# Decoder layer with linear attention, quantised MLP, softmax attention and expert mixture

A Trainium2 kernel in raw Bass, and a series of changes to it. Each change is traced through the code, then its result is given.

The kernel handles 64 tiles of 128 rows as 16 groups of four, in three phases: linear self-attention, a quantised feed-forward, then softmax attention over `ctx` with an expert mixture. Every engine walks a phase through `pipeline`, which peels the first and last steps and loops over the rest, and counting semaphores order all work between engines. For the softmax scores, `k_exp[0]` and `k_exp[1]` alternate by group and hold each key head in its own rows with zeros elsewhere. DMAs from SP fill the rows of heads 0 to 4 over cleared memory and raise `kexp_loaded`, while Pool's `spread_k` writes heads 5 to 7 whole, masked by `half_mask`, and raises `kexp_ready`. The tensor engine's `scores` waits for both, and its `s_done` lets the buffer be refilled two groups later.

## The inputs

The reference program's inputs, by name, type and shape:

~~~text
x: float32 [128, 64, 128]
ctx_1024: float32 [128, 64, 128]
mask_BxS2_ik0: int32 [128, 64]
L0_attn_ln1_g: float32 [128]
L0_attn_ln1_b: float32 [128]
L0_attn_wq: float32 [128, 128]
L0_attn_wk: float32 [128, 128]
L0_attn_wv: float32 [128, 128]
L0_attn_wo: float32 [128, 128]
L0_attn_ln2_g: float32 [128]
L0_attn_ln2_b: float32 [128]
L0_attn_w1: float32 [128, 512]
L0_attn_w2: float32 [512, 128]
L0_xattn_WQ: float32 [128, 128]
L0_xattn_WK: float32 [128, 128]
L0_xattn_WV: float32 [128, 128]
L0_xattn_WO: float32 [128, 128]
L0_ffn_cond: float32 [4, 512, 64]
L0_ffn_mask: float32 [4, 512]
L0_ffn_W_shared: float32 [128, 128]
L0_ffn_W_expert: float32 [128, 128]
L0_ffn_W_gate: float32 [128, 7]
L0_ffn_bias: float32 [128]
~~~

## The kernel

This version passes the check below. Parts that the changes do not touch are left out, as marked.

~~~python
from contextlib import ExitStack
import numpy as np
import concourse.bass as bass
from concourse import mybir
F32 = mybir.dt.float32
BF16 = mybir.dt.bfloat16
I32 = mybir.dt.int32
F32R = mybir.dt.float32r
ALU = mybir.AluOpType
ACT = mybir.ActivationFunctionType
AX = mybir.AxisListType
P = 128
B, S, D = 128, 64, 128
H = 16
DH = D // H
FF = 512
NF = FF // P
NT = B * S // P
TG = 4
NG = NT // TG
GW = TG * P
HV = DH + 1
HH = H // 2
FH = D // 2
HDMA = 5
KEXP = 4 * HH * TG * S
KDMA = 2 * HDMA * 16
NE = 7
TOPW = 8
EPS = 1e-5
DEN_EPS = 1e-6
LEVELS = 256
HALF = LEVELS // 2
QSTEP = 0.1
ROUND = 1.5 * 2.0 ** 23
NEG = -2.0 ** 32
LOWEST = -3.0e38
def decoder_layer(nc, x, ctx, mask, ln1_g, ln1_b, wq, wk, wv, wo, ln2_g, ln2_b, w1, w2,
                  xq, xk, xv, xo, w_shared_t, w_expert_t, w_gate, bias, out):
    es = ExitStack()
    def sb(name, shape, dt=F32):
        return es.enter_context(nc.sbuf_tensor(name, shape, dt))
    def pb(name, shape, dt=F32):
        return es.enter_context(nc.psum_tensor(name, shape, dt))
    def sem(name):
        return es.enter_context(nc.semaphore(name))
# ... lines 47 to 49 left out
    with es:
        X = sb("X", [P, NT, D])
# ... lines 52 to 56 left out
        w_xq = sb("w_xq", [P, D])
        w_xk = sb("w_xk", [P, D])
        w_xv = sb("w_xv", [P, D])
        w_xo = sb("w_xo", [P, D])
        w_moe = sb("w_moe", [P, 2 * D + NE])
        affine = sb("affine", [P, 4])
        bias_bc = sb("bias_bc", [P, D])
        mask_i = sb("mask_i", [P, NT], I32)
        row_scale = sb("row_scale", [P, NT])
        ident = sb("ident", [P, P])
        ident_bf = sb("ident_bf", [P, P], BF16)
        head_mask = sb("head_mask", [P, H, HV])
        half_mask = sb("half_mask", [P, HH])
        causal = sb("causal", [P, HH, S])
        causal_bf = sb("causal_bf", [P, HH * S], BF16)
        minus_half = sb("minus_half", [P, TG])
        minus_one = sb("minus_one", [P, TG])
        stats = sb("stats", [P, TG, 6])
        mv = [sb(f"mv{i}", [P, TG, 2]) for i in range(2)]
        veps = sb("veps", [P, TG])
        rstd = [sb(f"rstd{i}", [P, TG]) for i in range(2)]
        negm = sb("negm", [P, TG])
        offs = [sb(f"offs{i}", [P, TG]) for i in range(2)]
        stats_b = sb("stats_b", [P, TG, 6])
        mv_b = sb("mv_b", [P, TG, 2])
# ... lines 82 to 121 left out
        with ExitStack() as early_memory:
            X1 = early_memory.enter_context(nc.sbuf_tensor("X1", [P, NT, D], F32))
            arena = early_memory.enter_context(nc.sbuf_tensor("arena", [P, KEXP], F32))
# ... lines 125 to 142 left out
        def bank(i):
            return pair[i // 2][:, i % 2, :]
# ... lines 145 to 149 left out
        passed = {e.engine: sem(f"passed_{n}") for n, e in
                  (("act", nc.scalar), ("dve", nc.vector), ("pool", nc.gpsimd), ("sp", nc.sync))}
        class Norm:
            def __init__(self, name):
                self.stats, self.mv, self.eps, self.rstd, self.offs, self.done = (
                    sem(f"{name}_{n}") for n in ("stats", "mv", "eps", "rstd", "offs", "done"))
        ln1, ln2, ln_a, ln_b, ln_c = (Norm(n) for n in ("ln1", "ln2", "ln_a", "ln_b", "ln_c"))
        xn_xposed, hT_ready = sem("xn_xposed"), sem("hT_ready")
        q_done, kv_done = sem("q_done"), sem("kv_done")
# ... lines 159 to 163 left out
        att_xposed, attT_ready, proj_done = sem("att_xposed"), sem("attT_ready"), sem("proj_done")
        x1_ready, xs_ready = sem("x1_ready"), sem("xs_ready")
        h2_xposed, h2T_ready = sem("h2_xposed"), sem("h2T_ready")
        up_done, rnd_ready, lev_ready, gel_ready = (sem(n) for n in
            ("up_done", "rnd_ready", "lev_ready", "gel_ready"))
        low_ready = sem("low_ready")
        down_done, ysum_ready = sem("down_done"), sem("ysum_ready")
        y_copied, y_xposed, c_xposed, yT_ready, cT_ready = (sem(n) for n in
            ("y_copied", "y_xposed", "c_xposed", "yT_ready", "cT_ready"))
        xq_done, xk_done, qhigh_ready, qlow_ready, khigh_ready, klow_ready = (sem(n) for n in
            ("xq_done", "xk_done", "qhigh_ready", "qlow_ready", "khigh_ready", "klow_ready"))
        zeroed = sem("zeroed")
        kexp_ready = sem("kexp_ready")
        kexp_loaded = [sem(f"kexp_loaded{i}") for i in range(2)]
        xv_done, v2_ready = sem("xv_done"), sem("v2_ready")
        s_done, max_ready, sub_ready, exp_ready = (sem(n) for n in
            ("s_done", "max_ready", "sub_ready", "exp_ready"))
        p_xposed, pT_ready, pv_done = sem("p_xposed"), sem("pT_ready"), sem("pv_done")
        xrec_ready, xatt_ready, xatt_xposed, xattT_ready = (sem(n) for n in
            ("xrec_ready", "xatt_ready", "xatt_xposed", "xattT_ready"))
        xproj_done, y1_ready, y2_xposed, y2T_ready, y2b_ready = (sem(n) for n in
            ("xproj_done", "y1_ready", "y2_xposed", "y2T_ready", "y2b_ready"))
        moe_done, moe_ready = sem("moe_done"), sem("moe_ready")
        top_ready, topd_ready, tope_ready, gate_step, osum_ready = (sem(n) for n in
            ("top_ready", "topd_ready", "tope_ready", "gate_step", "osum_ready"))
        block = es.enter_context(nc.Block())
        def after(eng, semaphore, count):
            if not isinstance(count, int) or count > 0:
                eng.wait_ge(semaphore, count)
        def apart(eng):
            eng.sem_inc(passed[eng.engine])
        def early(s):
            return isinstance(s, int) and s < 0
        def next_phase(s):
            return s + 2 - NG if isinstance(s, int) and NG <= s + 2 < NG + 2 else None
        def pipeline(eng, step, first=-1, last=NG):
            for s in range(first, 2):
                step(s, s % 2)
            with eng.Fori(1, NG // 2 - 1) as i:
                step(i * 2, 0)
                step(i * 2 + 1, 1)
            for s in range(NG - 2, last + 1):
                step(s, s % 2)
        def exists(g):
            return not isinstance(g, int) or 0 <= g < NG
        def tiles(g):
            return bass.ds(g * TG, TG)
# ... lines 211 to 223 left out
        def ln_deviation(pool, ln, g, mv, veps, rstd):
            after(pool, ln.rstd, g)
            pool.wait_ge(ln.mv, g + 1)
            apart(pool)
            nc.gpsimd.tensor_scalar(veps[:, :], mv[:, :, 1], EPS, None, ALU.add).then_inc(ln.eps, 1)
            pool.wait_ge(ln.eps, g + 1)
            nc.gpsimd.tensor_tensor(rstd[:, :], veps[:, :], minus_half[:, :], ALU.pow)\
                .then_inc(ln.rstd, 1)
# ... lines 232 to 238 left out
        def ln_rows_act(act, ln, g, rows, outs, rstd, offs):
            act.wait_ge(ln.offs, g * 2 + 2)
            apart(act)
            for t in range(TG):
                last = nc.scalar.activation(outs(t), rows(t), ACT.Identity, bias=offs[:, t:t + 1],
                                            scale=rstd[:, t:t + 1])
            last.then_inc(ln.done, 1)
        def ln_rows(dve, ln, g, rows, outs, mv, rstd):
            dve.wait_ge(ln.rstd, g + 1)
            for t in range(TG):
                last = nc.vector.tensor_scalar(outs(t), rows(t), mv[:, t, 0:1], rstd[:, t:t + 1],
                                               ALU.subtract, ALU.mult)
            last.then_inc(ln.done, 1)
        weights1_sp = [(w_kv[:, 0:D], wk), (w_kv[:, D:2 * D], wv), (w_o[:, :], wo)]
        weights1_act = [(affine[:, 0:1], ln1_g), (affine[:, 1:2], ln1_b), (w_q[:, :], wq)]
# ... lines 254 to 260 left out
        ALL_WEIGHTS = 16 * len(weights)
        @block.sync
        def _(sp):
            def load_x(g, p):
                sp.dma_start(X[:, tiles(g), :], x_tiles[:, tiles(g), :]).then_inc(x_loaded[p], 16)
            def load_ctx(g, p):
                sp.dma_start(ctx_in[p][:, :, :], ctx_tiles[:, tiles(g), :])\
                    .then_inc(ctx_loaded[p], 16)
            def store(g):
                sp.wait_ge(ln_c.done, g + 1)
                sp.dma_start(out_tiles[:, tiles(g), :], X[:, tiles(g), :]).then_inc(out_stored, 16)
            load_x(0, 0)
# ... lines 273 to 277 left out
            with sp.Fori(1, NG // 2) as i:
                for p in range(2):
                    sp.wait_ge(x_loaded[p], i * 16)
                    load_x(i * 2 + p, p)
            load_ctx(0, 0)
            def spread_k(g, q):
                sp.wait_ge(klow_ready, g + 1)
                apart(sp)
                after(sp, s_done, g * TG - TG)
                if isinstance(g, int) and g < 2:
                    sp.wait_ge(zeroed, g + 1)
                for b in range(2):
                    for h in range(HDMA):
                        rows = slice(b * S + h * DH, b * S + (h + 1) * DH)
                        sp.dma_start(k_exp[q][rows, :, h, :].bitcast(F32),
                                     k_sb[rows, :, :].bitcast(F32)
                                     .rearrange("p c (a n) -> p (c a) n", a=2))\
                            .then_inc(kexp_loaded[q], 16)
            def phase3(s, p):
                if exists(s + 1):
                    spread_k(s + 1, 1 - p)
                if exists(s + 2):
                    after(sp, c_xposed, s + 1)
                    apart(sp)
                    load_ctx(s + 2, p)
                if exists(s - 2):
                    store(s - 2)
            pipeline(sp, phase3, last=NG + 1)
            sp.wait_ge(out_stored, 16 * NG)
        @block.gpsimd
        def _(pool):
            count = 0
            def const(op):
                nonlocal count
                count += 1
                op.then_inc(const_step, 1)
                pool.wait_ge(const_step, count)
            def deviation1(g, p):
                ln_deviation(pool, ln1, g, mv[p], veps, rstd[p])
                ln_offset(pool, ln1, g, mv[p], negm, rstd[p], offs[p])
            select = nc.gpsimd.affine_select
            nc.gpsimd.memset(minus_half[:, :], -0.5)
            nc.gpsimd.memset(minus_one[:, :], -1.0)
            const(nc.gpsimd.memset(ident[:, :], 0.0))
            const(select(out=ident[:, :], in_=ident[:, :], compare_op=ALU.not_equal, fill=1.0,
                         base=0, pattern=[[-1, P]], channel_multiplier=1))
            const(nc.gpsimd.memset(head_mask[:, :, :], 1.0))
            const(select(out=head_mask[:, :, :], in_=head_mask[:, :, :], compare_op=ALU.is_ge,
                         fill=0.0, base=0, pattern=[[-DH, H], [0, HV]], channel_multiplier=1))
            const(select(out=head_mask[:, :, :], in_=head_mask[:, :, :], compare_op=ALU.is_ge,
                         fill=0.0, base=DH - 1, pattern=[[DH, H], [0, HV]], channel_multiplier=-1))
            for i in range(2):
                const(nc.gpsimd.memset(v_ext[i][:, :, :, :], 0.0))
                for b in range(2):
                    half = v_ext[i][b * S:(b + 1) * S, :, b, :].rearrange("p t (h e) -> p t h e", e=HV)
                    const(nc.gpsimd.memset(half[:, :, :, DH:HV], 1.0))
                pool.sem_inc(const_ready)
                deviation1(i, i)
            const(nc.gpsimd.memset(causal[:, :, :], 0.0))
            const(nc.gpsimd.memset(half_mask[:, :], 1.0))
            for b in range(2):
                m = half_mask[b * S:(b + 1) * S, :]
                const(select(out=m, in_=m, compare_op=ALU.is_ge, fill=0.0, base=0,
                             pattern=[[-DH, HH]], channel_multiplier=1))
                const(select(out=m, in_=m, compare_op=ALU.is_ge, fill=0.0, base=DH - 1,
                             pattern=[[DH, HH]], channel_multiplier=-1))
                c = causal[b * S:(b + 1) * S, :, :]
                const(select(out=c, in_=c, compare_op=ALU.is_ge, fill=NEG, base=0,
                             pattern=[[0, HH], [-1, S]], channel_multiplier=1))
            for i in range(2):
                const(nc.gpsimd.memset(q_bd[i][:, :, :, :].bitcast(F32), 0.0))
                const(nc.gpsimd.memset(v2[i][:, :, :, :, :], 0.0))
                for h in range(2):
                    const(nc.gpsimd.memset(v2[i][h * S:(h + 1) * S, :, :, h, DH:HV], 1.0))
                const(nc.gpsimd.memset(moe_e[i][:, :, D + NE:], LOWEST))
            pool.sem_inc(const_ready)
            def phase1(s, p):
                if exists(s - 2):
                    r = s - 2
                    pool.wait_ge(x1_ready, r + 1)
                    nc.gpsimd.tensor_tensor(X[:, tiles(r), :], X[:, tiles(r), :],
                                            X1[:, tiles(r), :], ALU.add).then_inc(xs_ready, 1)
                if exists(s + 2) and not early(s):
                    deviation1(s + 2, p)
                if next_phase(s) is not None:
                    ln_deviation(pool, ln2, next_phase(s), mv[p], veps, rstd[p])
            def phase2(s, p):
                if exists(s + 2) and not early(s):
                    ln_deviation(pool, ln2, s + 2, mv[p], veps, rstd[p])
                if exists(s - 1):
                    after(pool, ln_a.done, s - 2)
                    ln_deviation(pool, ln_a, s - 1, mv_b, veps_b, rstd_b[1 - p])
                    ln_offset(pool, ln_a, s - 1, mv_b, negm_b, rstd_b[1 - p], offs_b[1 - p])
            def copy_y(g, p):
                pool.wait_ge(ln_a.done, g + 1)
                pool.wait_ge(h2_xposed, NG - 1 if isinstance(g, int) and g == 0 else NG)
                after(pool, y_xposed, g - 1)
                apart(pool)
                nc.gpsimd.tensor_copy(y_in[p][:, :, :], X[:, tiles(g), :]).then_inc(y_copied, 1)
            def spread_k(g, q, heads):
                for h in heads:
                    last = nc.gpsimd.tensor_scalar(
                        k_exp[q][:, :, h, :],
                        k_sb[:, :, :].bitcast(F32).rearrange("p c (a n) -> p (c a) n", a=2),
                        half_mask[:, h:h + 1], 0.0, ALU.mult, ALU.add)
                return last
            def zero(buffer, quarters):
                for c in quarters:
                    last = nc.gpsimd.memset(buffer[:, c, 0:HDMA, :].bitcast(F32), 0.0)
                return last
            def phase3(s, p):
                if exists(s + 2) and not early(s):
                    copy_y(s + 2, p)
                g, q = s + 1, 1 - p
                if exists(g):
                    pool.wait_ge(klow_ready, g + 1)
                    after(pool, s_done, g * TG - TG)
                    apart(pool)
                    spread_k(g, q, range(HDMA, HH - 1))
                if exists(s - 1):
                    ln_deviation(pool, ln_b, s - 1, mv_b, veps_b, rstd_b[0])
                if exists(g):
                    spread_k(g, q, range(HH - 1, HH)).then_inc(kexp_ready, 1)
                if exists(s - 1):
                    r = s - 1
                    pool.wait_ge(ln_b.done, r + 1)
                    after(pool, moe_ready, r * TG)
                    for t in range(TG):
                        last = nc.gpsimd.tensor_tensor(y2b[:, t, :], y2[:, t, :], bias_bc[:, :],
                                                       ALU.add)
                    last.then_inc(y2b_ready, 1)
                if exists(s - 2):
                    ln_deviation(pool, ln_c, s - 2, mv_c, veps_c, rstd_c)
            pipeline(pool, phase1, last=NG + 1)
            for s in range(2):
                phase2(s, s)
                last = zero(k_exp[0], range(2 * s, 2 * s + 2))
            last.then_inc(zeroed, 1)
            pipeline(pool, phase2, first=2, last=NG - 2)
            copy_y(0, 0)
            copy_y(1, 1)
            phase2(NG - 1, 1)
            pool.wait_ge(w_loaded, ALL_WEIGHTS)
            phase3(-1, 1)
            phase2(NG, 0)
            pool.wait_ge(ln2.done, NG)
            zero(k_exp[1], range(4)).then_inc(zeroed, 1)
            pool.wait_ge(ln_a.done, NG)
            pipeline(pool, phase3, first=0, last=NG + 1)
        @block.scalar
        def _(act):
            for dst, src in weights1_act:
                act.dma_start(dst, src).then_inc(w1_loaded, 16)
            nc.scalar.preload_act_table(ACT.Exp)
            def phase1(s, p):
                g, q, r = s + 1, 1 - p, s - 1
                if exists(g):
                    after(act, xn_xposed, g - 1)
                    ln_rows_act(act, ln1, g, lambda t: X[:, g * TG + t, :],
                                lambda t: xn[q][:, t, :], rstd[q], offs[q])
                    if isinstance(g, int) and g == 0:
                        act.wait_ge(w1_loaded, PHASE1_WEIGHTS)
                        act.wait_ge(const_ready, 2)
                    act.wait_ge(xn_xposed, g + 1)
                    after(act, q_done, g - 1)
                    nc.scalar.activation(hT[q][:, :], bank(0), ACT.Identity, bias=affine[:, 1:2],
                                         scale=affine[:, 0:1]).then_inc(hT_ready, 1)
                if exists(r):
                    act.wait_ge(att_xposed, r + 1)
                    after(act, proj_done, r)
                    nc.scalar.activation(attT[:, :], bank(4), ACT.Copy).then_inc(attT_ready, 1)
                if exists(g):
                    act.wait_ge(kv_done, g + 1)
                    after(act, phiq_ready, g - 1)
                    kv = pair[3][:, :, :].rearrange("p a (t c) -> p (a t) c", c=2 * D)
                    nc.scalar.activation(expqk[q][:, 1, :].rearrange("p (t d) -> p t d", d=D),
                                         kv[:, :, 0:D], ACT.Exp).then_inc(expk_ready, 1)
                    after(act, kvsum_done, g * TG - TG)
                    for b in range(2):
                        rows = slice(b * S, (b + 1) * S)
                        last = nc.scalar.activation(
                            v_ext[q][rows, :, b, :].rearrange("p t (h e) -> p t h e", e=HV)[:, :, :, 0:DH],
                            kv[rows, :, D:2 * D].rearrange("p t (h e) -> p t h e", e=DH), ACT.Copy)
                    last.then_inc(v_ready, 1)
                    act.wait_ge(q_done, g + 1)
                    nc.scalar.activation(expqk[q][:, 0, :], bank(1), ACT.Exp).then_inc(expq_ready, 1)
# ... lines 464 to 473 left out
            def phase2(s, p):
                g, q = s + 1, 1 - p
                if exists(s):
                    round_up(s, 0)
                    round_up(s, 1)
                    after(act, down_done, s - 1)
                    for f in range(2, NF):
                        round_up(s, f)
                        gelu(s, p, f - 2)
                if exists(s - 2):
                    o = s - 2
                    ln_rows_act(act, ln_a, o, lambda t: X[:, o * TG + t, :],
                                lambda t: X[:, o * TG + t, :], rstd_b[p], offs_b[p])
                if exists(g):
                    act.wait_ge(h2_xposed, g + 1)
                    after(act, up_done, g * NF - NF)
                    nc.scalar.activation(hT[q][:, :], bank(0), ACT.Identity, bias=affine[:, 3:4],
                                         scale=affine[:, 2:3]).then_inc(h2T_ready, 1)
                if exists(s):
                    gelu(s, p, NF - 2)
                    gelu(s, p, NF - 1)
            def probabilities(n, par):
                for half in range(2):
                    act.wait_ge(sub_ready, n * 2 + half + 1)
                    apart(act)
                    part = s_sub[par][:, 512 * half:512 * (half + 1)]
                    nc.scalar.activation(part, part, ACT.Exp, scale=row_scale[:, bass.ds(n, 1)])\
# ... lines 501 to 506 left out
            def phase3(s, p, slots=range(TG)):
                nxt, prev, q = s + 1, s - 1, 1 - p
                for t in slots:
                    if t == 0 and exists(nxt):
                        act.wait_ge(c_xposed, nxt + 1)
                        after(act, xv_done, nxt)
                        nc.scalar.activation(cT[:, :], bank(5), ACT.Copy).then_inc(cT_ready, 1)
                        act.wait_ge(y_xposed, nxt + 1)
                        after(act, xq_done, nxt)
                        nc.scalar.activation(yT[:, :], bank(4), ACT.Copy).then_inc(yT_ready, 1)
                    if exists(s):
                        copy_pT(s * TG + t, t % 2)
                    if t == 0 and exists(nxt):
                        act.wait_ge(xk_done, nxt + 1)
                        if exists(s):
                            act.wait_ge(kexp_ready, s + 1)
                            act.wait_ge(kexp_loaded[p], (s - p) * (KDMA // 2) + KDMA)
                        nc.scalar.activation(k_sb[:, 0, :], bank(5), ACT.Copy)\
                            .then_inc(khigh_ready, 1)
                    if t == 0 and exists(prev):
                        act.wait_ge(xatt_xposed, prev + 1)
                        after(act, xproj_done, prev)
                        nc.scalar.activation(attT[:, :], bank(6), ACT.Copy).then_inc(xattT_ready, 1)
                    if exists(s) if t < TG - 1 else exists(nxt):
                        probabilities(s * TG + t + 1, (t + 1) % 2)
                    if t == 1 and exists(nxt):
                        act.wait_ge(xq_done, nxt + 1)
                        after(act, s_done, nxt * TG - TG)
                        for b in range(2):
                            rows = slice(b * S, (b + 1) * S)
# ... lines 537 to 575 left out
        def _(dve):
# ... lines 577 to 583 left out
            def constants():
                dve.wait_ge(w_loaded, ALL_WEIGHTS)
                nc.vector.tensor_scalar(row_scale[:, :], mask_i[:, :], 0.0, float(DH) ** -0.5,
                                        ALU.is_equal, ALU.mult).then_inc(const_dve, 1)
                dve.wait_ge(const_ready, 3)
                nc.vector.tensor_copy(ident_bf[:, :], ident[:, :]).then_inc(const_dve, 1)
# ... lines 590 to 596 left out
            def kv_sum(n, t):
                dve.wait_ge(kvsum_done, n + 1)
                after(dve, num_done, n - 1)
                nc.vector.tensor_tensor(
                    kv_m[t % 2][:, :, :],
                    bank(2 + t % 2)[:, 0:2 * H * HV].rearrange("p (b c) -> p b c", b=2),
                    head_mask[:, :, :].rearrange("p h e -> p (h e)").unsqueeze(1)
                    .broadcast_to([P, 2, H * HV]), ALU.mult).then_inc(kvm_ready, 1)
            def attend(s, p, half):
                k = s * 2 + half
# ... lines 607 to 615 left out
                nc.vector.tensor_tensor(
                    att[p][:, 2 * half:2 * half + 2, :].rearrange("p t (h e) -> p (t h) e", e=DH),
                    src[:, :, 0:DH], rec[:, :].unsqueeze(2).broadcast_to([P, 2 * H, DH]),
                    ALU.mult).then_inc(att_ready, 1)
            def phase1(s, p):
                g, q, r = s + 1, 1 - p, s - 2
                if exists(s):
                    kv_sum(s * TG, 0)
                    kv_sum(s * TG + 1, 1)
                if exists(r):
                    dve.wait_ge(proj_done, r + 1)
                    nc.vector.tensor_tensor(X1[:, tiles(r), :], X[:, tiles(r), :],
                                            bank(4).rearrange("p (t d) -> p t d", d=D), ALU.add)\
                        .then_inc(x1_ready, 1)
                if exists(s + 2) and not early(s):
                    statistics1(s + 2, p)
                if next_phase(s) is not None:
                    statistics2(next_phase(s), p)
                if exists(s):
                    kv_sum(s * TG + 2, 2)
                    attend(s, p, 0)
                    kv_sum(s * TG + 3, 3)
                if exists(g):
                    dve.wait_ge(expk_ready, g + 1)
                    nc.vector.tensor_scalar(expqk[q][:, 1, :], expqk[q][:, 1, :], 1.0, None, ALU.min)\
                        .then_inc(mink_ready, 1)
                if exists(s):
                    attend(s, p, 1)
                if exists(g):
                    dve.wait_ge(mink_ready, g + 1)
                    dve.wait_ge(v_ready, g + 1)
                    kv = pair[3][:, :, :].rearrange("p a (t c) -> p (a t) c", c=2 * D)
                    nc.vector.scalar_tensor_tensor(
                        phi_k[q][:, :, :], kv[:, :, 0:D], 1.0,
                        expqk[q][:, 1, :].rearrange("p (t d) -> p t d", d=D), ALU.add, ALU.max)\
                        .then_inc(phik_ready, 1)
                    dve.wait_ge(expq_ready, g + 1)
                    nc.vector.tensor_scalar(expqk[q][:, 0, :], expqk[q][:, 0, :], 1.0, None, ALU.min)\
                        .then_inc(minq_ready, 1)
                    dve.wait_ge(minq_ready, g + 1)
                    after(dve, num_done, g * TG - TG)
                    nc.vector.scalar_tensor_tensor(phi_q[q][:, :], bank(1), 1.0, expqk[q][:, 0, :],
                                                   ALU.add, ALU.max).then_inc(phiq_ready, 1)
            def quantise(k, f):
                dve.wait_ge(rnd_ready, k + 1)
# ... lines 661 to 666 left out
            def phase2(s, p):
                g, q, r = s + 1, 1 - p, s - 1
                if exists(s):
                    for f in range(NF // 2):
                        quantise(s * NF + f, f)
                if exists(g):
                    after(dve, h2_xposed, g - 1)
                    ln_rows(dve, ln2, g, lambda t: X1[:, g * TG + t, :], lambda t: xn[q][:, t, :],
                            mv[q], rstd[q])
                if exists(s):
                    for f in range(NF // 2, NF):
                        quantise(s * NF + f, f)
                if exists(s + 2) and not early(s):
                    statistics2(s + 2, p)
                if exists(r):
                    dve.wait_ge(down_done, r + 1)
                    dve.wait_ge(xs_ready, r + 1)
                    nc.vector.tensor_tensor(X[:, tiles(r), :], X[:, tiles(r), :],
                                            bank(6 + q).rearrange("p (t d) -> p t d", d=D), ALU.add)\
                        .then_inc(ysum_ready, 1)
                    dve.wait_ge(ysum_ready, r + 1)
                    ln_statistics(dve, ln_a, r, lambda t: X[:, r * TG + t, :], stats_b, mv_b,
                                  ln_a.offs, r * 2)
            def xattend(n, p, t):
                dve.wait_ge(pv_done, n + 1)
                src = bank(7)[:, 0:H * HV].rearrange("p (h e) -> p h e", e=HV)
                nc.vector.reciprocal(rec[:, 0:H], src[:, :, DH]).then_inc(xrec_ready, 1)
                dve.wait_ge(xrec_ready, n + 1)
                nc.vector.tensor_tensor(att[p][:, t, :].rearrange("p (h e) -> p h e", e=DH),
                                        src[:, :, 0:DH],
                                        rec[:, 0:H].unsqueeze(2).broadcast_to([P, H, DH]),
                                        ALU.mult).then_inc(xatt_ready, 1)
            def shift(n, par):
                dve.wait_ge(s_done, n + 1)
                scores = pair[par][:, :, :].rearrange("p a (h k) -> p (a h) k", k=S)
                nc.vector.tensor_reduce(neg_max[par][:, :], scores, AX.X, ALU.max, negate=True)\
# ... lines 703 to 705 left out
                for half in range(2):
                    heads = slice(HH * half, HH * (half + 1))
                    nc.vector.tensor_tensor(
                        s_sub[par][:, 512 * half:512 * (half + 1)].rearrange("p (h k) -> p h k", k=S),
                        scores[:, heads, :],
                        neg_max[par][:, heads].unsqueeze(2).broadcast_to([P, HH, S]),
                        ALU.add).then_inc(sub_ready, 1)
            def gate_top(g, p):
                apart(dve)
# ... lines 715 to 742 left out
            def mixture(g, p):
                for t in range(TG):
                    last = nc.vector.scalar_tensor_tensor(
                        moe_s[p][:, t, :], moe_e[p][:, t, 0:D], top_sum[:, t:t + 1],
                        moe_s[p][:, t, :], ALU.mult, ALU.add)
                last.then_inc(osum_ready, 1)
                dve.wait_ge(osum_ready, g + 1)
                ln_statistics(dve, ln_c, g, lambda t: moe_s[p][:, t, :], stats_c, mv_c,
                              ln_c.done, g)
            def k_low(g):
                dve.wait_ge(khigh_ready, g + 1)
                nc.vector.tensor_tensor(k_sb[:, 1, :], bank(5), k_sb[:, 0, :].bitcast(F32),
                                        ALU.subtract).then_inc(klow_ready, 1)
            def q_low(g, p):
                dve.wait_ge(qhigh_ready, g + 1)
                for b in range(2):
                    rows = slice(b * S, (b + 1) * S)
                    last = nc.vector.tensor_tensor(
                        q_bd[p][rows, 1, :, rows],
                        bank(4)[rows, :].rearrange("p (n k) -> p n k", k=S),
                        q_bd[p][rows, 0, :, rows].bitcast(F32), ALU.subtract)
                last.then_inc(qlow_ready, 1)
            def collect(n, t, p):
                dve.wait_ge(moe_done, n + 1)
                src = bank([4, 5, 6, 4][t])
                nc.vector.tensor_tensor(moe_s[p][:, t, :], src[:, 0:D], y2b[:, t, :], ALU.add)
                nc.vector.tensor_copy(moe_e[p][:, t, 0:D + NE], src[:, D:2 * D + NE])\
                    .then_inc(moe_ready, 1)
            def phase3(s, p, slots=range(TG)):
                prev, old, q = s - 1, s - 2, 1 - p
                for t in slots:
                    if t == 0 and exists(old):
                        gate_weights(old)
                    if t == 2 and exists(prev):
                        after(dve, y2_xposed, prev)
                        after(dve, y2b_ready, prev)
                        ln_rows(dve, ln_b, prev, lambda t: X[:, prev * TG + t, :],
                                lambda t: y2[:, t, :], mv_b, rstd_b[0])
                    if exists(s) if t < TG - 1 else exists(s + 1):
                        shift(s * TG + t + 1, (t + 1) % 2)
                    if t == 1 and exists(prev):
                        dve.wait_ge(xproj_done, prev + 1)
                        nc.vector.tensor_tensor(X[:, tiles(prev), :], X[:, tiles(prev), :],
                                                bank(6).rearrange("p (t d) -> p t d", d=D), ALU.add)\
                            .then_inc(y1_ready, 1)
                        dve.wait_ge(y1_ready, prev + 1)
                        ln_statistics(dve, ln_b, prev, lambda t: X[:, prev * TG + t, :],
                                      stats_b, mv_b, ln_b.done, prev)
                    if t == 2 and exists(old):
                        mixture(old, p)
                    if t == 3 and exists(prev):
                        dve.wait_ge(y2b_ready, prev + 1)
                        for u in range(2):
                            collect(prev * TG + u, u, q)
                    if t == 0 and exists(s + 1):
                        k_low(s + 1)
                    if exists(s):
                        if t == 0:
                            after(dve, xatt_xposed, s - 1)
                        xattend(s * TG + t, p, t)
                    if t == 1 and exists(s + 1):
                        q_low(s + 1, q)
                    if t == 3 and exists(prev):
                        for u in range(2, TG):
                            collect(prev * TG + u, u, q)
                        dve.wait_ge(moe_ready, s * TG)
                        gate_top(prev, q)
                    if t == 3 and exists(old):
                        ln_rows(dve, ln_c, old, lambda t: moe_s[p][:, t, :],
                                lambda t: X[:, old * TG + t, :], mv_c, rstd_c)
            pipeline(dve, phase1, last=NG - 2)
            phase2(-1, 1)
            phase1(NG - 1, 1)
            constants()
            phase1(NG, 0)
            phase1(NG + 1, 1)
            pipeline(dve, phase2, first=0, last=NG - 1)
            phase3(-1, 1, slots=(0, 1))
            phase2(NG, 0)
            phase3(-1, 1, slots=(2, 3))
            dve.wait_ge(ln_a.offs, 2 * NG)
            pipeline(dve, phase3, first=0, last=NG + 1)
        @block.tensor
        def _(pe):
            pe.wait_ge(w1_loaded, PHASE1_WEIGHTS)
            pe.wait_ge(const_ready, 1)
            def transposes(src, dst, done):
                for t in range(TG):
                    last = nc.tensor.transpose(dst[:, P * t:P * (t + 1)], src[:, t, :], ident[:, :])
                last.then_inc(done, 1)
            def kv_products(s, p, t):
                n = s * TG + t
# ... lines 835 to 853 left out
            def phase1(s, p):
# ... lines 855 to 858 left out
                if exists(g):
                    pe.wait_ge(ln1.done, g + 1)
                    after(pe, hT_ready, g)
                    transposes(xn[q], bank(0), xn_xposed)
# ... lines 863 to 898 left out
            def phase2(s, p, blocks=range(NF)):
                g, q, r = s + 1, 1 - p, s - 1
                if exists(s):
                    pe.wait_ge(h2T_ready, s + 1)
                    for f in blocks:
                        if isinstance(s, int) and s == 0 and f == 2:
                            pe.wait_ge(x1_ready, NG)
                        up(s, p, f)
                for t in range(TG):
                    if t == 2 and exists(g):
                        pe.wait_ge(ln2.done, g + 1)
                        after(pe, h2T_ready, g)
                        transposes(xn[q], bank(0), h2_xposed)
                    if exists(r):
                        if t == 0:
                            pe.wait_ge(gel_ready, r * NF + NF)
                            after(pe, ysum_ready, r - 1)
                        for f in range(NF):
                            last = nc.tensor.matmul(bank(6 + q)[:, P * t:P * (t + 1)],
                                                    gel[:, q, f, P * t:P * (t + 1)], w_2[:, f, :],
                                                    start=(f == 0), stop=(f == NF - 1))
                if exists(r):
                    last.then_inc(down_done, 1)
            def scores(n, t, p):
                if t == 0:
                    pass
                after(pe, pT_ready, n - 1)
                for half in range(2):
                    for qpart, kpart in ((0, 0), (0, 1), (1, 0)):
                        nc.tensor.matmul(
                            pair[t % 2][:, half, :],
                            q_bd[p][:, qpart, half * TG + t, :],
                            k_exp[p][:, 2 * kpart + half, :, t * S:(t + 1) * S],
                            start=(qpart + kpart == 0), stop=False)
                    last = nc.tensor.matmul(pair[t % 2][:, half, :], ident_bf[:, :],
                                            causal_bf[:, :], start=False, stop=True)
                last.then_inc(s_done, 1)
            def turn_probabilities(n, t):
                flat = pair[t % 2][:, :, :].rearrange("p a c -> p (a c)")
                for i in range(HH):
                    if i % (HH // 2) == 0:
                        pe.wait_ge(exp_ready, n * 2 + (2 * i) // HH + 1)
                    last = nc.tensor.transpose(flat[:, P * i:P * (i + 1)],
                                               s_sub[t % 2][:, P * i:P * (i + 1)], ident[:, :])
                last.then_inc(p_xposed, 1)
            def weigh_values(n, t, p):
# ... lines 945 to 953 left out
                last.then_inc(pv_done, 1)
            def project_qk(src, w, dst, done):
                for half in range(2):
                    for b in range(2):
                        last = nc.tensor.matmul(
# ... lines 959 to 961 left out
                            start=True, stop=True)
                last.then_inc(done, 1)
            def project_v():
                for u in range(2 * TG):
# ... lines 966 to 973 left out
                                 w_moe[:, :], start=True, stop=True).then_inc(moe_done, 1)
            def phase3(s, p, slots=range(TG)):
                g, q, r = s + 1, 1 - p, s - 1
                for t in slots:
                    if t == 0 and exists(g):
                        after(pe, moe_ready, s * TG - TG - 2)
                        after(pe, klow_ready, g)
                        pe.wait_ge(ctx_loaded[q], (g - q) * 8 + 16)
                        transposes(ctx_in[q], bank(5), c_xposed)
                    if t < TG - 1 and exists(s):
                        scores(s * TG + t + 1, t + 1, p)
                    if t == TG - 1 and exists(g):
                        pe.wait_ge(kexp_ready, g + 1)
                        pe.wait_ge(kexp_loaded[q], (g - q) * (KDMA // 2) + KDMA)
                        pe.wait_ge(qlow_ready, g + 1)
                        scores(g * TG, 0, q)
                    if t == 0 and exists(g):
                        after(pe, moe_ready, s * TG - TG)
                        after(pe, v2_ready, g)
                        pe.wait_ge(y_copied, g + 1)
                        transposes(y_in[q], bank(4), y_xposed)
                    if exists(s):
                        turn_probabilities(s * TG + t, t)
                    if t == 1 and exists(r):
                        pe.wait_ge(xattT_ready, r + 1)
# ... lines 999 to 1006 left out
                    if t == 3 and exists(r):
                        pe.wait_ge(y2T_ready, r + 1)
                        if exists(g):
                            pe.wait_ge(v2_ready, g + 1)
                            pe.wait_ge(klow_ready, g + 1)
                        moe(r, 0)
                        moe(r, 1)
# ... lines 1014 to 1027 left out
                    if t == 2 and exists(r):
                        pe.wait_ge(ln_b.done, r + 1)
                        transposes(y2, bank(6), y2_xposed)
                    if t == 3 and exists(r):
# ... lines 1032 to 1054 left out
_ORDER = ["x", "ctx_1024", "mask_BxS2_ik0", "L0_attn_ln1_g", "L0_attn_ln1_b", "L0_attn_wq",
# ... lines 1056 to 1058 left out
def kernel(**inputs):
# ... lines 1060 to 1074 left out
    for n in _ORDER:
        v = np.ascontiguousarray(a[n])
        arrays[f"in_{n}"] = v
        args.append(nc.dram_tensor(f"in_{n}", v.shape, mybir.dt.from_np(v.dtype),
                                   kind="ExternalInput").ap())
    args.append(nc.dram_tensor("out_rows", (tokens, width), F32, kind="ExternalOutput").ap())
# ... lines 1081 to 1084 left out
~~~

## The check

Each version is built for the chip and then run in the instruction-level simulator with its race detector on. The run must end, and the outputs must be finite and agree with the reference within bounds. A version can fail by a data race (a PSUM bank conflict among them), a semaphore race, a deadlock, NaN or inf, wrong values, a read of memory that it has not written, or a refusal by the build. The simulator fills memory that was never written with NaN and refuses most reads of bytes that still belong to an earlier tile.

## Change 1, to the kernel above

~~~diff
--- before.py
+++ after.py
@@ -381,9 +381,10 @@
                         k_sb[:, :, :].bitcast(F32).rearrange("p c (a n) -> p (c a) n", a=2),
                         half_mask[:, h:h + 1], 0.0, ALU.mult, ALU.add)
                 return last
-            def zero(buffer, quarters):
-                for c in quarters:
-                    last = nc.gpsimd.memset(buffer[:, c, 0:HDMA, :].bitcast(F32), 0.0)
+            def zero(buffer, eighths):
+                for c in eighths:
+                    last = nc.gpsimd.memset(
+                        buffer[:, c // 2, (c % 2) * 4:(c % 2) * 4 + 4, :].bitcast(F32), 0.0)
                 return last
             def phase3(s, p):
                 if exists(s + 2) and not early(s):
@@ -411,7 +412,7 @@
             pipeline(pool, phase1, last=NG + 1)
             for s in range(2):
                 phase2(s, s)
-                last = zero(k_exp[0], range(2 * s, 2 * s + 2))
+                last = zero(k_exp[0], range(4 * s, 4 * s + 4))
             last.then_inc(zeroed, 1)
             pipeline(pool, phase2, first=2, last=NG - 2)
             copy_y(0, 0)
@@ -421,7 +422,7 @@
             phase3(-1, 1)
             phase2(NG, 0)
             pool.wait_ge(ln2.done, NG)
-            zero(k_exp[1], range(4)).then_inc(zeroed, 1)
+            zero(k_exp[1], range(8)).then_inc(zeroed, 1)
             pool.wait_ge(ln_a.done, NG)
             pipeline(pool, phase3, first=0, last=NG + 1)
         @block.scalar
~~~

The change makes `zero` clear all eight heads of a `k_exp` buffer in eight four-head memsets instead of heads 0 to 4 in four, and adjusts all its calls to match. Two things are to be checked: whether the newly cleared heads 5 to 7 hold nothing still needed when each memset runs, and whether the new ranges clear every element that the DMAs into `k_exp` leave unwritten in heads 0 to 4.

Heads 5 to 7 belong to Pool's `spread_k`, called with `range(HDMA, HH - 1)` and `range(HH - 1, HH)`, which writes every row of a head from `k_sb`. The `k_exp[0]` memsets precede `phase3(-1, 1)`, with `pool.wait_ge(ln.eps, g + 1)` on newer Pool instructions in between. The `k_exp[1]` memsets precede `phase3(0, 0)`, where `g` and `q` are 1. No key still needed is lost. At the second place, `c // 2` takes 0 to 3 and `(c % 2) * 4` takes 0 and 4, so all 32 quarter-heads are cleared.

The order of the two writers remains. An odd index clears heads 4 to 7 of `k_exp[1]`, and `spread_k` then writes head 5. Between them Pool waits for `ln_a.done`, `h2_xposed`, `y_xposed` at 1 and `klow_ready` at 2. These rest on work ahead of the memsets or on group 1's keys. The memsets raise `zeroed`, which SP waits for.

Two Pool writes of head 5 therefore have no wait between them that covers the memset. The Trainium skill's GPSIMD Engine Reference gives each core its own partitions, instruction after instruction, so a chip should keep the order; the check's rule is broken: a data race.

Verdict: it fails with a data race.

Result: the version failed with a data race.

~~~text
RaceCondition: Single-core race (core 0)
WRITE(k_exp1) without proper synchronization with prior op WRITE(k_exp1) which is Pool instruction #227, but this WRITE is only synchronized with Pool instructions through #225.
Prior Instruction I-619 :  PL Memset out=[dt.float32@k_exp1_set+1024:[[8192, 128], [1, 1024]]] mode=Const constant=0 
Current Instruction I-634 :  PL TensorScalarPtr out=[dt.float32r@k_exp1_set+1280:[[8192, 128], [2048, 4], [1, 256]]] in=[dt.float32@k_sb_set:[[1024, 128], [1, 1024]], dt.float32@half_mask_set+5:[[8, 128], [1, 1]], 0] op0=AluOpType.mult reverse0=False op1=AluOpType.add reverse1=False apply_transpose=False is_tensor_scalar_addr=False is_scalar_tensor_tensor=False is_tensor_tensor_scan=False negate_second_output=False 
~~~

## Change 2, to the kernel above

~~~diff
--- before.py
+++ after.py
@@ -817,9 +817,8 @@
             phase1(NG, 0)
             phase1(NG + 1, 1)
             pipeline(dve, phase2, first=0, last=NG - 1)
-            phase3(-1, 1, slots=(0, 1))
             phase2(NG, 0)
-            phase3(-1, 1, slots=(2, 3))
+            phase3(-1, 1)
             dve.wait_ge(ln_a.offs, 2 * NG)
             pipeline(dve, phase3, first=0, last=NG + 1)
         @block.tensor
@@ -983,7 +982,6 @@
                     if t < TG - 1 and exists(s):
                         scores(s * TG + t + 1, t + 1, p)
                     if t == TG - 1 and exists(g):
-                        pe.wait_ge(kexp_ready, g + 1)
                         pe.wait_ge(kexp_loaded[q], (g - q) * (KDMA // 2) + KDMA)
                         pe.wait_ge(qlow_ready, g + 1)
                         scores(g * TG, 0, q)
~~~

The change runs the vector engine's `phase3(-1, 1)` whole after `phase2(NG, 0)` and removes the tensor engine's wait on `kexp_ready` before `scores(g * TG, 0, q)`. Two things are to be checked: whether `phase2(NG, 0)` can finish on every engine before `k_low(0)` and `q_low(0, 0)` run, and whether the remaining waits order `scores` after every write of the `k_exp` heads it reads.

The vector engine's `phase2(NG, 0)` runs only its `exists(r)` branch, with `r` 15. It waits for `down_done` and `xs_ready` at 16 and for its own `ysum_ready`, and hands `ln_statistics` the count `r * 2`, 30, on `ln_a.offs`. Pool's `phase2(NG - 1, 1)`, which handles group 14, stands ahead of its `phase3(-1, 1)`. These waits name neither `klow_ready` nor `qlow_ready`, so nothing in the printed lines keeps `k_low(0)` and `q_low(0, 0)` from following.

Group 0 of `k_exp[0]` has two writers, both released by `klow_ready` at 1. SP's ten DMAs fill heads 0 to 4 and bring `kexp_loaded[0]` to 160. Pool's `spread_k` writes heads 5, 6 and 7, and its last instruction raises `kexp_ready`.

The reader is `k_exp[p][:, 2 * kpart + half, :, t * S:(t + 1) * S]`, all eight heads. Its remaining waits are `kexp_loaded[0]` at 160, which counts only the DMAs, and `qlow_ready` at 1, raised by the vector engine from query data. Neither follows Pool's writes, so the matmul can read head 5 while Pool is still to write it. On a chip too the scores could take stale memory; it is a data race.

Verdict: it fails with a data race.

Result: the version failed with a data race.

~~~text
RaceCondition: Single-core race (core 0)
READ(k_exp0) without proper synchronization with prior op WRITE(k_exp0) which is Pool instruction #215, but this READ is only synchronized with Pool instructions through #214.
Prior Instruction I-599 :  PL TensorScalarPtr out=[dt.float32r@k_exp0_set+1280:[[8192, 128], [2048, 4], [1, 256]]] in=[dt.float32@k_sb_set:[[1024, 128], [1, 1024]], dt.float32@half_mask_set+5:[[8, 128], [1, 1]], 0] op0=AluOpType.mult reverse0=False op1=AluOpType.add reverse1=False apply_transpose=False is_tensor_scalar_addr=False is_scalar_tensor_tensor=False is_tensor_tensor_scan=False negate_second_output=False 
[cut]
~~~

## Change 3, to the kernel above

~~~diff
--- before.py
+++ after.py
@@ -381,9 +381,10 @@
                         k_sb[:, :, :].bitcast(F32).rearrange("p c (a n) -> p (c a) n", a=2),
                         half_mask[:, h:h + 1], 0.0, ALU.mult, ALU.add)
                 return last
-            def zero(buffer, quarters):
-                for c in quarters:
-                    last = nc.gpsimd.memset(buffer[:, c, 0:HDMA, :].bitcast(F32), 0.0)
+            def zero(buffer, eighths):
+                for c in eighths:
+                    last = nc.gpsimd.memset(
+                        buffer[:, c // 2, (c % 2) * 4:(c % 2) * 4 + 4, :].bitcast(F32), 0.0)
                 return last
             def phase3(s, p):
                 if exists(s + 2) and not early(s):
@@ -411,7 +412,7 @@
             pipeline(pool, phase1, last=NG + 1)
             for s in range(2):
                 phase2(s, s)
-                last = zero(k_exp[0], range(2 * s, 2 * s + 2))
+                last = zero(k_exp[0], range(4 * s, 4 * s + 4))
             last.then_inc(zeroed, 1)
             pipeline(pool, phase2, first=2, last=NG - 2)
             copy_y(0, 0)
~~~

The change redefines `zero` to clear four heads of one `k_exp` quarter per index, and doubles the ranges passed for `k_exp[0]`, leaving the `k_exp[1]` call as printed. Two things are to be checked: whether heads 5 to 7 of `k_exp[0]` hold nothing still needed when cleared, and whether `zero(k_exp[1], range(4))` clears every element that the DMAs leave unwritten and `scores` reads.

For `k_exp[0]`, indices 0 to 7 clear all four quarters, heads 5 to 7 included. Pool's `spread_k` writes those heads whole in `phase3(-1, 1)`, and the `phase2` steps in between make Pool wait on `ln.eps` from its own newer instructions. No key still needed is cleared there.

`zero(k_exp[1], range(4))` now gives `c // 2` the values 0, 0, 1, 1. Quarters 2 and 3, the low key parts that `2 * kpart + half` picks, stay uncleared. The DMAs write 16 of 128 rows per head, so in heads 0 to 4 `scores` would take 112 rows of leftover memory. That is a fault too, but those scores first wait for `kexp_ready` at 2.

Pool raises that after head 7, and the earlier write of head 5 already breaks. Index 1 cleared heads 4 to 7 of quarter 0. From there to `spread_k` for group 1, Pool waits for `ln_a.done`, `h2_xposed`, `y_xposed` at 1 and `klow_ready` at 2, none of them raised by the memsets or by work that waits for them; the memsets raise `zeroed`, for SP. Memset and `spread_k` write head 5 of `k_exp[1]` with no wait between them that covers the memset, a data race met before any score of group 1.

Verdict: it fails with a data race.

Result: the version failed with a data race.

~~~text
RaceCondition: Single-core race (core 0)
WRITE(k_exp1) without proper synchronization with prior op WRITE(k_exp1) which is Pool instruction #227, but this WRITE is only synchronized with Pool instructions through #225.
Prior Instruction I-619 :  PL Memset out=[dt.float32@k_exp1_set+1024:[[8192, 128], [1, 1024]]] mode=Const constant=0 
Current Instruction I-630 :  PL TensorScalarPtr out=[dt.float32r@k_exp1_set+1280:[[8192, 128], [2048, 4], [1, 256]]] in=[dt.float32@k_sb_set:[[1024, 128], [1, 1024]], dt.float32@half_mask_set+5:[[8, 128], [1, 1]], 0] op0=AluOpType.mult reverse0=False op1=AluOpType.add reverse1=False apply_transpose=False is_tensor_scalar_addr=False is_scalar_tensor_tensor=False is_tensor_tensor_scan=False negate_second_output=False 
~~~
